# A change to a kernel

A Trainium2 kernel in Tile. Each change is traced through the code before it is run; then its result is given, and at the end why.

## The inputs

From the reference program:

~~~python
kernel_name = 'mk_perceiver_d2_seqx_r4_5b85a5'
~~~

The reference program's inputs, by name, type and shape:

~~~text
x: float32 [64, 64, 256]
ctx_1024: float32 [64, 256, 256]
mask_BxS2_ik0: int32 [64, 256]
L0_xattn_Wq: float32 [256, 256]
L0_xattn_bq: float32 [256]
L0_xattn_Wk: float32 [256, 256]
L0_xattn_bk: float32 [256]
L0_xattn_Wv: float32 [256, 256]
L0_xattn_bv: float32 [256]
L0_xattn_Wo: float32 [256, 256]
L0_xattn_bo: float32 [256]
L0_attn_context: float32 [2, 512, 192]
L0_attn_Wq: float32 [256, 1024]
L0_attn_Wk: float32 [192, 1024]
L0_attn_Wv: float32 [192, 1024]
L0_attn_Wout: float32 [1024, 256]
L0_attn_bout: float32 [256]
L0_ffn_ew: float32 [6, 3]
L0_ffn_act_w: float32 [6]
L0_ffn_We: float32 [20, 256, 256]
L0_ffn_be: float32 [20, 256]
L0_ffn_Wq: float32 [6, 256, 256]
L0_ffn_Wk: float32 [6, 256, 256]
L0_ffn_Wv: float32 [6, 256, 256]
L0_ffn_Wo: float32 [6, 256, 256]
L0_ffn_ln_g: float32 [256]
L0_ffn_ln_b: float32 [256]
L1_attn_A: float32 [16]
L1_attn_W_b: float32 [16, 256]
L1_attn_b_b: float32 [16]
L1_attn_W_c: float32 [256, 16]
L1_attn_b_c: float32 [256]
L1_attn_D: float32 [256]
L1_attn_W_t: float32 [1, 256]
L1_attn_b_t: float32 [1]
L1_attn_W_o: float32 [256, 256]
L1_attn_b_o: float32 [256]
L1_ffn_W_fc: float32 [1024, 256]
L1_ffn_b_fc: float32 [1024]
L1_ffn_A_fc: float32 [16, 256]
L1_ffn_B_fc: float32 [1024, 16]
L1_ffn_W_proj: float32 [256, 1024]
L1_ffn_b_proj: float32 [256]
L1_ffn_A_proj: float32 [16, 1024]
L1_ffn_B_proj: float32 [256, 16]
~~~

## The kernel

This version passes the check below. Parts that the changes do not touch are left out, as marked.

~~~python
import math
from contextlib import ExitStack
import concourse.bass as bass
import concourse.tile as tile
from concourse import mybir
from concourse.masks import make_identity
from concourse._compat import with_exitstack
class Event:
    def __init__(self):
        self.t = None
class Res:
    def __init__(self, n):
# ... lines 13 to 16 left out
class Sched:
# ... lines 18 to 29 left out
        self.mode, self.aware, self.change, self.stick = "PE", False, 0.0, 0.0
# ... lines 31 to 52 left out
    def rel(self, r):
        r.free.append(self.cur.ready)
    def delay(self, ns):
        self.cur.ready += ns
# ... lines 57 to 153 left out
PSUM = bass.MemoryType.PSUM
# ... lines 155 to 157 left out
def PE(n, cols=512):
    return "PE", n * PE_NS.get(cols, max(108.7, cols / 2.4))
# ... lines 160 to 163 left out
def DVE(n, ap=0):
# ... lines 165 to 172 left out
class Ctx:
    def __init__(self, tc, es):
        self.tc, self.nc, self.es = tc, tc.nc, es
# ... lines 176 to 179 left out
        cp = es.enter_context(tc.tile_pool(name="const", bufs=1))
        self.ident = cp.tile([128, 128], F32, name="ident")
# ... lines 182 to 193 left out
    def front3(self):
# ... lines 195 to 197 left out
        self.stay.append(p.tile([128, 1024], F32, name="stay3"))
# ... lines 199 to 207 left out
class Buf:
    def __init__(self, k, es, name, bufs, shape, dtype=F32, space=None, first=False, **kw):
        self.up = 1e6 if first else 0
        if space:
            kw["space"] = space
        self.pool = es.enter_context(k.tc.tile_pool(name=name, bufs=bufs, reuse_waits="tile", **kw))
        self.name, self.shape, self.dtype, self.res, self.k = name, shape, dtype, Res(bufs), k
    def get(self):
        yield self.res
        return self.pool.tile(self.shape, self.dtype, name=self.name)
    def on(self, op):
        yield op[0], op[1], self.res
        self.k.s.cur.prio -= self.up
        return self.pool.tile(self.shape, self.dtype, name=self.name)
    def rel(self):
        self.k.s.cur.prio += self.up
        self.k.s.rel(self.res)
# ... lines 225 to 237 left out
    (k.nc.vector if w == "DVE" else k.nc.gpsimd).tensor_tensor(lo, src, f(hi), ALU.subtract)
def split_ps(k, hi, lo, ps, n, bias=None, scale=None):
    nc = k.nc
    ap = bias is not None or scale is not None and not isinstance(scale, float)
    hf = f(hi) if hi.dtype == F32R else hi
    yield ACT(n, ap)
    if bias is not None:
        nc.scalar.activation(hi, ps, AF.Identity, bias=bias)
    elif scale is not None:
        nc.scalar.activation(hi, ps, AF.Copy, scale=scale)
    else:
        nc.scalar.copy(hi, ps)
    yield DVE(n, ap)
    if bias is not None:
        nc.vector.scalar_tensor_tensor(lo, ps, bias, hf, ALU.add, ALU.subtract)
    elif scale is not None:
        nc.vector.scalar_tensor_tensor(lo, ps, scale, hf, ALU.mult, ALU.subtract)
    else:
        nc.vector.tensor_tensor(lo, ps, hf, ALU.subtract)
# ... lines 257 to 264 left out
def layernorm(k, pool, xn, x, n, act=False):
    nc = k.nc
    st = pool.tile([128, n, 6], F32, name="ln_st")
    mv = pool.tile([128, n, 2], F32, name="ln_mv")
    rs = pool.tile([128, n], F32, name="ln_rs")
    for t in range(n):
        yield "DVE", 480
        nc.vector.bn_stats(st[:, t], x[:, t])
        nc.vector.bn_aggr(mv[:, t], st[:, t])
    yield "POOL", 800
    nc.gpsimd.tensor_scalar(rs, mv[:, :, 1], LN_EPS, None, ALU.add)
    nc.gpsimd.tensor_tensor(rs, rs, k.mhalf[:, :n], ALU.pow)
    if act:
        nb = mv[:, :, 0]
        yield "POOL", 500 * n
        for t in range(n):
            nc.gpsimd.tensor_scalar(nb[:, t:t + 1], nb[:, t:t + 1], rs[:, t:t + 1], -1.0, ALU.mult, ALU.mult)
    for t in range(n):
        if act:
            yield ACT(256, 1)
            nc.scalar.activation(xn[:, t], x[:, t], AF.Identity, bias=nb[:, t:t + 1], scale=rs[:, t:t + 1])
            continue
        yield "DVE", 323
        nc.vector.tensor_scalar(xn[:, t], x[:, t], mv[:, t, 0:1], rs[:, t:t + 1], ALU.subtract, ALU.mult)
def transpose_split(k, b1, hi, lo, src, n, scale=None):
    for c in range(2):
        ps = (yield from b1.on(PE(n, 128)))[:, :n * 128]
        for t in range(n):
            k.nc.tensor.transpose(ps[:, t * 128:(t + 1) * 128], src[:, t, c * 128:(c + 1) * 128], k.ident)
        yield from split_ps(k, hi[:, c], lo[:, c], ps, n * 128, scale=scale)
        b1.rel()
def load_wT(k, wp, tp, b1, name, w, n_out, n_in, perm=None):
# ... lines 297 to 321 left out
        row = tp.tile([1, n], F32, name="rowf")
# ... lines 323 to 336 left out
def load_hl(k, tp, hi, lo, dram, n, scale=None):
# ... lines 338 to 348 left out
def copy16(k, out, in_, n, dve, act):
    if (yield [("DVE", dve), ("ACT", act)]) == "ACT":
        k.nc.scalar.copy(out, in_)
    else:
        k.nc.vector.tensor_copy(out, in_)
class Ring:
    def __init__(self, tiles):
        self.tiles, self.res = list(tiles), Res(len(tiles))
    def get(self):
        yield self.res
        return self.tiles.pop(0)
    def rel(self, k, t):
        self.tiles.append(t)
        k.s.rel(self.res)
P1 = dict(xg=2, xn=2, xh=2, qm=2, cn=2, ch=2, kc=3, vv=3, mr=2, nx=3, nr=2, pT=3, ot=2, o=2, oh=2, xo=3, b1=4, t=4)
def stage1(k, x_in, x_out, ctx, ctxT, mask, wq, bq, wk, bk, wv, bv, wo, bo, beside, nu=32):
    nc, tc, s = k.nc, k.tc, k.s
    s.ahead, s.margin = 0.1, 4
    es = ExitStack()
    with es:
# ... lines 369 to 371 left out
        W = {}
        wev = {n: Event() for n in "kvqom"}
        b1 = Buf(k, es, "b1", P1["b1"], [128, 512], F32, PSUM)
# ... lines 375 to 451 left out
        xnp = Buf(k, es, "xn", P1["xn"], [128, 2, 256])
# ... lines 453 to 465 left out
        sp = pool("s1s", 6)
# ... lines 467 to 483 left out
        def qgroup(g):
            xg = yield from xp.get()
            yield Q(256)
            k.dma(xg, x_in[g * 256:(g + 1) * 256].rearrange("(t p) d -> p t d", p=128))
            xn = yield from xnp.get()
# ... lines 489 to 527 left out
        def keep(u, chl):
            cT = yield from ctp.get()
# ... lines 530 to 535 left out
        def unit(u):
            cn = yield from cnp.get()
# ... lines 538 to 563 left out
        two = [slice(32 * i, 32 * i + 2) for i in range(4)]
        def batch(u, b, o):
            g, gb = u // 2, 2 * (u % 2) + b
            q_, k_ = qm[g], kc[u]
            sc = yield from scp.on(("PR", 1350))
# ... lines 569 to 590 left out
            sc = yield from scp.on(("PR", 1350))
# ... lines 592 to 607 left out
            for c in range(2):
                yield ACT(1024, 1)
                nc.scalar.activation(pT[:, c].rearrange("p i m s -> p i (m s)"), sc[:, :, 256 * c:256 * c + 256], AF.Exp,
                                     bias=W["mc"][:, c, 2 * u + b:2 * u + b + 1], scale=0.25)
# ... lines 612 to 614 left out
            av = (yield from b1.on(("PC", 1300)))[:, 0:256].rearrange("p (a s) -> p a s", a=4)
# ... lines 616 to 626 left out
        def attend(u):
# ... lines 628 to 642 left out
            for a in range(4):
                nc.tensor.transpose(ps[:, 128 * a:128 * a + 128], o[:, a].rearrange("p b s -> p (b s)"), k.ident)
            otp.rel()
            pv = ps.rearrange("p (h d) -> p h d", d=32)
            r = sp.tile([128, 16], F32, name="r")
            on = yield from op.get()
            yield "DVE", 480
            nc.vector.reciprocal(r, pv[:, :, 16])
            nc.vector.tensor_tensor(on, pv[:, :, 0:16], r.unsqueeze(2).to_broadcast([128, 16, 16]), ALU.mult)
            b1.rel()
            ps = yield from b1.on(PE(2, 128))
            for c in range(2):
                nc.tensor.transpose(ps[:, 128 * c:128 * c + 128], on[:, 8 * c:8 * c + 8].rearrange("p h d -> p (h d)"), k.ident)
# ... lines 656 to 658 left out
            yield from split_ps(k, oh, ol, ps[:, 0:256].rearrange("p (c s) -> p c s", c=2), 256)
# ... lines 660 to 683 left out
        tp = tes.enter_context(tc.tile_pool(name="s1t", bufs=P1["t"], side="right"))
# ... lines 685 to 688 left out
P2 = dict(xn=1,xh=2,q=4,e=3,p=4,pT=4,ot=11,xo=1)
# ... lines 690 to 692 left out
    two = [view(k.stay[i], F16, "p (j l s) -> p j l s", j=2, l=2) for i in (1, 2)]
# ... lines 694 to 697 left out
def queries_of(k, b1, w, xhl, q, begun=None):
    ps = yield from b1.on(PE16(6, 512))
# ... lines 700 to 702 left out
    yield from split_ps(k, q[:, 0], q[:, 1], ps, 512, scale=2.0 ** -19)
    b1.rel()
def prepare2(k, x_in, context, wq, wk, wv, wout, bout):
    nc, tc, s = k.nc, k.tc, k.s
    es = k.es.enter_context(ExitStack())
    wp = es.enter_context(tc.tile_pool(name="s2w", bufs=1, side="right"))
    dr = es.enter_context(tc.tile_pool(name="s2d", bufs=1, space=bass.MemoryType.DRAM))
# ... lines 710 to 718 left out
    def all_(b1):
        es2 = ExitStack()
        t1 = es2.enter_context(tc.tile_pool(name="s2t1", bufs=1, side="right"))
        cT = t1.tile([128, 2, 2, 1024], F32R, name="cT")
# ... lines 723 to 729 left out
        with tc.tile_pool(name="s2t2", bufs=1, side="right") as t2p:
            cn = t2p.tile([128, 8, 192], F32, name="cn")
            yield Q(768)
            k.dma(cn, context.rearrange("b (t p) c -> p (b t) c", p=128))
            sq = t2p.tile([128, 192], F32, name="sq")
            for t in range(8):
                yield ACT(192)
                nc.scalar.activation(sq, cn[:, t], AF.Square, accum_out=mt[:, 8 + t:9 + t])
            yield DVE(8)
            nc.vector.tensor_reduce(mt[:, 0:1], mt[:, 8:16], AX.X, ALU.max)
            for t2 in range(2):
                for c, m in parts:
                    ps = yield from b1.on(PE(4, 128))
                    for t in range(4):
                        nc.tensor.transpose(ps[:m, t * 128:t * 128 + 128], cn[:, 4 * t2 + t, 128 * c:128 * c + m], k.ident)
                    cs = slice(512 * t2, 512 * t2 + 512)
                    yield from split_ps(k, cT[:m, 0, c, cs], cT[:m, 1, c, cs], ps[:m], 512)
# ... lines 747 to 760 left out
        ps = yield from b1.on(PE(1))
        nc.tensor.transpose(ps[:8, :128], mt[:, :8], k.ident)
# ... lines 763 to 766 left out
        ps = yield from b1.on(PE(1))
        nc.tensor.transpose(ps[:1, :8], m8, k.ident[:8, :8])
# ... lines 769 to 785 left out
        for i, j in ((0, 1), (1, 3), (2, 5), (5, 7)):
            nc.vector.tensor_scalar(r[:, j:j + 1], r[:, j:j + 1], 2.0 ** -15, None, ALU.mult)
            nc.vector.reciprocal(o[:, i:i + 1], r[:, j:j + 1])
# ... lines 789 to 791 left out
        ps = yield from b1.on(PE(1))
# ... lines 793 to 803 left out
        def project(lhs, rhs, scale, out):
# ... lines 805 to 807 left out
            yield from split_ps(k, t[:, 0], t[:, 1], ps, 512, scale=scale)
# ... lines 809 to 814 left out
        for h in range(8):
            ths = []
            for n in range(2):
                ns = slice(512 * n, 512 * n + 512)
                ths.append(s.spawn(project((hl, slice(h * 128, h * 128 + 128)), (cT, ns), ksc, lambda t, h=h, ns=ns: k.dma(kd[h, :, :, ns], t)), prio=s.curprio()))
# ... lines 820 to 822 left out
        for t in range(8):
            ths = []
            for n in range(2):
# ... lines 826 to 829 left out
                ths.append(s.spawn(project((cT, slice(t * 128, t * 128 + 128)), (hl, ns), vsc, out), prio=s.curprio()))
# ... lines 831 to 833 left out
        for c in range(2):
            t = yield from raw(wq, c, 128)
            yield from split_ps(k, hl[:, 0, c], hl[:, 1, c], t, 1024, scale=wqsc)
# ... lines 837 to 841 left out
        for c in range(2):
# ... lines 843 to 845 left out
            yield from split_ps(k, hl[:, c, 0], hl[:, c, 1], t, 1024, scale=wosc)
# ... lines 847 to 849 left out
        row = yield from row_hl(k, t1, t1, "bout", bout, 256)
        ps = yield from b1.on(PE(1, 256))
# ... lines 852 to 867 left out
        xn = k.stay[2].rearrange("p (t d) -> p t d", t=4)
        yield Q(512)
        k.dma(xn, x_in[0:512].rearrange("(t p) d -> p t d", p=128))
        yield from layernorm(k, k.fs, xn, xn, 4)
        yield from transpose_split(k, b1, xhl[:, 0], xhl[:, 1], xn, 4, scale=2.0 ** 11)
        for h in range(4):
            yield from queries_of(k, b1, wqs[h], xhl, qs[h])
    return dict(all=all_, kd=kd, vd=vd, qd=qd, od=od, cst=cst, bod=bod)
def stage2(k, x_in, x_out, p2, beside, ng=8):
# ... lines 877 to 879 left out
    es = ExitStack()
    with es:
# ... lines 882 to 895 left out
        b1 = Buf(k, es, "b1", 1, [128, 512], F32, PSUM, first=True)
        scp = Buf(k, es, "sc", 3, [128, 1024], F32, PSUM)
        avp = Buf(k, es, "av", 1, [128, 512], F32, PSUM)
        xnp = Buf(k, es, "xn", P2["xn"], [128, 4, 256])
        xhr = Ring([pool("xhl", 1, reuse_waits="tile").tile([128, 2, 2, 512], F16, name="xhl")])
        qr = Ring([])
# ... lines 902 to 906 left out
        sp = pool("s2s", 6)
# ... lines 908 to 915 left out
        def norm(g):
            xn = yield from xnp.get()
            yield Q(512)
            k.dma(xn, x_in[g * 512:(g + 1) * 512].rearrange("(t p) d -> p t d", p=128))
            yield from layernorm(k, sp, xn, xn, 4)
            xhl = xs[g] = yield from xhr.get()
            yield from transpose_split(k, b1, xhl[:, 0], xhl[:, 1], xn, 4, scale=2.0 ** 11)
            xnp.rel()
            s.set(xready[g])
        def tile_(g, h, qt, q, pT):
            sc = yield from scp.on(PE16(6, 512))
            qs = slice(128 * qt, 128 * qt + 128)
            for n in range(2):
                ns = slice(512 * n, 512 * n + 512)
                mm3(k, sc[:, ns], [(q[:, 0, qs], q[:, 1, qs])], [(kT[h][:, 0, ns], kT[h][:, 1, ns])])
            mx = sp.tile([128, 1], F32, name="mx")
            yield "DVE", 1220
            nc.vector.tensor_reduce(mx, sc, AX.X, ALU.max, negate=True)
# ... lines 934 to 936 left out
            rs = sp.tile([128, 1], F32, name="rs")
            yield "ACT", 1400
            nc.scalar.activation(e, sc, AF.Exp, bias=mx, scale=esc, accum_out=rs)
# ... lines 940 to 953 left out
        def queries(g, h, box):
            yield xready[g]
            if g == 0 and h < 4:
                yield begun[h - 1] if h else xready[0]
                s.set(begun[h])
                box.append(fq[h])
# ... lines 960 to 965 left out
            box.append(q)
        def head(g, h):
# ... lines 968 to 973 left out
            for q2 in range(2):
                pT = yield from ptp.get()
                pts.append(pT)
                if q2 == 1:
                    s.set(taken[8 * g + h])
                ths.append([s.spawn(tile_(g, h, 2 * q2 + i, q, pT), prio=s.curprio() + 0.1 * q2) for i in range(2)])
            av = None
            for q2 in range(2):
# ... lines 982 to 985 left out
                if av is None:
                    av = yield from avp.get()
                pT = pts[q2]
                out = av[:, 256 * q2:256 * q2 + 256]
# ... lines 990 to 1000 left out
            yield from split_ps(k, ot[:, 0], ot[:, 1], av, 512, scale=2.0 ** -14)
# ... lines 1002 to 1051 left out
NODES = 6
EDGES = []
_l = 0
for _c in range(NODES):
    _n = min(_c + 1, 5)
    EDGES.append((_l + _n - 1, _l, _l + _n // 2, _c - 1, _c - _n, _c - _n + _n // 2))
    _l += _n
RS32 = 32 ** -0.5
P3 = dict(S=4, qc=4, kc=5, vn=5, wt=8, e=2, p=1, pX=2, pT=1, b1=4, node=16)
def nodes_front(k):
    hl = [view(t, F32R, "p (l c s) -> p l c s", l=2, c=2) for t in k.F]
    two = lambda i: [view(k.stay[i], F32, "p (j c s) -> p j c s", j=2, c=2)[:, j] for j in range(2)]
    return hl[:4], hl[4:], two(3), two(0) + two(1), two(2)
def node_input(k, b1, x_in, g, x, node):
    yield Q(256)
    k.dma(x, x_in[g * 256:g * 256 + 256].rearrange("(t p) d -> p t d", p=128))
    yield from layernorm(k, k.fs, x, x, 2, act=True)
    yield from transpose_split(k, b1, node[:, 0], node[:, 1], x, 2)
def prepare3(k, x_in, ew, act_w, We, be, Wq, Wk, Wv, Wo, ln_g, ln_b):
    nc, tc, s = k.nc, k.tc, k.s
    es, es2 = k.es.enter_context(ExitStack()), ExitStack()
    wp = es.enter_context(tc.tile_pool(name="s3w", bufs=1, side="right"))
    wdr = es.enter_context(tc.tile_pool(name="s3d", bufs=1, space=bass.MemoryType.DRAM)).tile([NODES, 128, 5, 2, 512], F32R, name="wdr")
    bias = wp.tile([128, NODES, 3, 2], F32, name="bias")
    R = {}
    def all_(b1):
        if True:
            tp = es2.enter_context(tc.tile_pool(name="s3t", bufs=1, side="right"))
            sc = tp.tile([128, 24], F32, name="sc")
            for d, v in ((sc[:, 0:18], ew.rearrange("a b -> (a b)").unsqueeze(0).to_broadcast([128, 18])),
                         (sc[:, 18:24], act_w.unsqueeze(0).to_broadcast([128, 6]))):
# ... lines 1083 to 1108 left out
            def prep(c, tp):
                eq, ek, ev = EDGES[c][:3]
                e0, e1, e2, ac = sc[:, 3 * c:3 * c + 1], sc[:, 3 * c + 1:3 * c + 2], sc[:, 3 * c + 2:3 * c + 3], sc[:, 18 + c:19 + c]
                def put(j, ps=None, sb=None, scale=None):
                    o = tp.tile([128, 2, 512], F32R, name="xh")
                    if ps is not None:
                        yield from split_ps(k, o[:, 0], o[:, 1], ps, 512, scale=scale)
# ... lines 1116 to 1123 left out
                def fold(j, e, w, scale):
# ... lines 1125 to 1128 left out
                    eh = tp.tile([128, 2, 2, 256], F32R, name="eh")
                    ps = yield from b1.on(PE(4, 128))
                    for m in range(2):
                        for i in range(2):
                            nc.tensor.transpose(ps[:, 256 * m + 128 * i:256 * m + 128 * i + 128], we[:, i, 128 * m:128 * m + 128], k.ident)
                    yield from split_ps(k, flat(eh[:, 0]), flat(eh[:, 1]), ps, 512)
                    b1.rel()
                    for i in range(2):
# ... lines 1137 to 1140 left out
                        mm3(k, ps[:, 256 * i:256 * i + 256], [(eh[:, 0, m, 128 * i:128 * i + 128], eh[:, 1, m, 128 * i:128 * i + 128]) for m in range(2)],
# ... lines 1142 to 1145 left out
                yield from col(wx, bcol[:, eq], bias[:, c, 1], scale=e0)
                yield from put(0, sb=we, scale=e0)
                wx, _ = yield from fold(2, ek, Wk[c], e1)
                yield from col(wx, bcol[:, ek], bias[:, c, 2], scale=e1)
# ... lines 1150 to 1156 left out
                if c < NODES - 1:
                    yield from col(wo, bv, bias[:, c, 0], scale=ac, add=bq)
# ... lines 1159 to 1171 left out
                    r = R["row"] = wp.tile([128, 256], F32R, name="brow")
# ... lines 1173 to 1196 left out
    return dict(all=all_, wdr=wdr, bias=bias, ln=(ln_g, ln_b), R=R)
def stage3(k, x_in, x_out, p3, beside, last, ng=16):
# ... lines 1199 to 1201 left out
    wdr, bias, R = (p3[n] for n in ("wdr", "bias", "R"))
    with ExitStack() as es:
        pool = lambda name, bufs, **kw: es.enter_context(tc.tile_pool(name=name, bufs=bufs, **kw))
        wp = pool("s3r", 1, reuse_waits="tile")
        gb = wp.tile([128, 2, 256], F32, name="gb")
        vnr = Ring([wp.tile([128, 2, 8, 32], F32, name=f"vn{i}") for i in range(P3["vn"])])
        fn, fw, fx, fk, fq = nodes_front(k)
        more = lambda name, n, sh, dt=F32: [pool(f"{name}{i}", 1, reuse_waits="tile").tile(sh, dt, name=f"{name}{i}") for i in range(n)]
        wr = Ring(more("wt", P3["wt"] - 4, [128, 2, 2, 256], F32R))
        nr = Ring(more("node", P3["node"] - 4, [128, 2, 2, 256], F32R))
        b1 = Buf(k, es, "b1", P3["b1"], [128, 512], F32, PSUM)
        sc = pool("sc", 1, space=PSUM).tile([128, 4, 512], F32, name="sc")
        scr = Ring([sc[:, :, 0:256]])
        avr = Ring([sc[:, 2 * i:2 * i + 2, 256:512] for i in range(2)])
        kcr = Ring(fk + more("kc", P3["kc"] - 4, [128, 2, 256]))
        qcr = Ring(fq + more("qc", P3["qc"] - 2, [128, 2, 256]))
        k.lent = nr, kcr
        ep = Buf(k, es, "e", P3["e"], [128, 4, 4, 64])
        pp = Buf(k, es, "p", P3["p"], [128, 2, 1024], U16)
        pxp = Buf(k, es, "pX", P3["pX"], [128, 2, 8, 128], U16)
        ptp = Buf(k, es, "pT", P3["pT"], [128, 4, 2, 128])
        ctp = Buf(k, es, "cT", 2, [128, 2, 2, 256], F32R)
        xr = Ring(fx)
        xop = Buf(k, es, "xo", 4, [128, 256])
        yp = Buf(k, es, "y", 2, [128, 256])
        sp = pool("s3s", 6)
        flight, early = Res(P3["S"]), Res(0)
        waves, n = [], 0
        while n < ng:
            m = P3["S"]
            m = min(m, ng - n)
            waves.append(list(range(n, n + m)))
# ... lines 1234 to 1241 left out
        def weights():
            for w in range(len(waves)):
                for c in range(NODES):
                    for j in (2, 3, 1, 0, 4):
                        if w == c == 0 and j != 4:
                            t = fw[(2, 3, 1, 0).index(j)]
                        else:
                            t = yield from wr.get()
                            s.delay(2000)
# ... lines 1251 to 1264 left out
        def both(gens):
            ths = [s.spawn(g, prio=s.curprio()) for g in gens]
            for t in ths:
                yield t
# ... lines 1269 to 1274 left out
        def sub(g):
# ... lines 1276 to 1291 left out
            def project(c, n, j, out, m, i, done):
# ... lines 1293 to 1297 left out
                col = bias[:, c, i, m:m + 1]
                if (yield [ACT(256, 1), DVE(256, 1)]) == "ACT":
                    nc.scalar.activation(out[:, m], ps, AF.Identity, bias=col)
# ... lines 1301 to 1303 left out
            def keys(c):
# ... lines 1305 to 1317 left out
                pv, col = ps.rearrange("p (m s) -> p m s", m=2), bias[:, c, 2]
                if (yield [("ACT", 730), ("DVE", 610)]) == "ACT":
                    for m in range(2):
                        nc.scalar.activation(t[:, m], pv[:, m], AF.Identity, bias=col[:, m:m + 1])
                else:
                    nc.vector.tensor_tensor(t, pv, col.unsqueeze(2).to_broadcast([128, 2, 256]), ALU.add)
# ... lines 1324 to 1355 left out
            def attention(c, box):
# ... lines 1357 to 1359 left out
                yield "PB", 880, scr.res
                sc = scr.tiles.pop(0)
                for b in range(4):
                    bs = slice(64 * b, 64 * b + 64)
                    for m in range(2):
                        for i in range(4):
                            r = slice(32 * i, 32 * i + 32)
                            nc.tensor.matmul(sc[64 * m:64 * m + 64, i, bs], q_[r, m, bs], k_[r, m, bs], start=True, stop=True)
                qcr.rel(k, q_)
                kcr.rel(k, k_)
                sv = sc.rearrange("p i (b s) -> p i b s", b=4)
                mx = sp.tile([128, 4, 4], F32, name="mx")
# ... lines 1372 to 1375 left out
                nc.vector.tensor_tensor(e, sv, mx.unsqueeze(3).to_broadcast([128, 4, 4, 64]), ALU.subtract)
                scr.rel(k, sc)
                yield ACT(1024)
                nc.scalar.activation(e, e, AF.Exp, scale=RS32)
                sm = sp.tile([128, 4, 4], F32, name="sm")
                yield "DVE", 1470
                nc.vector.tensor_reduce(sm, e, AX.X, ALU.add)
                nc.vector.reciprocal(sm, sm)
                yield "POOL", 1950
                nc.gpsimd.tensor_tensor(e, e, sm.unsqueeze(3).to_broadcast([128, 4, 4, 64]), ALU.mult)
                p = yield from pp.get()
                eh = halves(e.rearrange("p i b s -> p (i b s)"))
                yield from both(copy16(k, p[:, h], eh[:, h], 1024, 900, 1150) for h in range(2))
                ep.rel()
                pX = yield from pxp.get()
                yield QX
                nc.sync.dma_start_transpose(pX.rearrange("p l n s -> p (l n) s"), p.rearrange("p l s -> p (l s)"))
                pp.rel()
                pT = yield from ptp.get()
                ph = halves(pT.rearrange("p i a s -> p (i a s)"))
                yield from both(copy16(k, ph[:, h], pX[:, h].rearrange("p n s -> p (n s)"), 1024, 1100, 1400) for h in range(2))
                pxp.rel()
                yield vev[c]
                vn = vs[c]
                s.delay(700)
                yield "PB", 830, avr.res
                av = avr.tiles.pop(0)
                for p in range(2):
                    for m in range(2):
                        for b in range(2):
                            for i in range(4):
                                r, c0 = slice(64 * b, 64 * b + 64), 128 * m + 64 * p
                                nc.tensor.matmul(av[32 * i:32 * i + 32, b, c0:c0 + 64], vn[r, p, 4 * m + i], pT[r, i, p, 64 * m:64 * m + 64],
                                                 start=True, stop=True, tile_position=(64 * b, 32 * i))
                ptp.rel()
                vnr.rel(k, vn)
                cT = yield from ctp.get()
                hi, lo = (cT[:, l].rearrange("p m (a b s) -> p b (m a) s", b=2, s=64) for l in range(2))
                yield from split_ps(k, hi, lo, av.rearrange("p b (n s) -> p b n s", s=64), 512)
                avr.rel(k, av)
                box.append(cT)
# ... lines 1417 to 1432 left out
            for c in range(NODES):
# ... lines 1434 to 1449 left out
                cT = box[0]
# ... lines 1451 to 1453 left out
                if c < NODES - 1:
                    nodes[c] = yield from nr.get()
                    for m in range(2):
                        ps = (yield from b1.on(PE(12, 256)))[:, 0:256]
                        ms = slice(128 * m, 128 * m + 128)
                        mm3(k, ps, [hl(w0, q, ms) for q in range(2)] + [hl(w4, q, ms) for q in range(2)],
                            [hl(nodes[n], q) for q in range(2)] + [hl(cT, q) for q in range(2)])
                        yield from split_ps(k, nodes[c][:, 0, m], nodes[c][:, 1, m], ps, 256, bias=bias[:, c, 0, m:m + 1])
# ... lines 1462 to 1467 left out
                else:
                    for p in range(2):
# ... lines 1470 to 1475 left out
                        nc.tensor.matmul(out, k.ones, R["row"], start=True, stop=False)
                        mm3(k, out, [hl(nodes[n], q, ts) for q in range(2)] + [hl(cT, q, ts) for q in range(2)],
# ... lines 1478 to 1482 left out
            for p in range(2):
                yield xrd[p]
                out = ps[:, 256 * p:256 * p + 256]
                st = sp.tile([128, 6], F32, name="st")
                mv = sp.tile([128, 2], F32, name="mv")
                rs = sp.tile([128, 1], F32, name="rs")
                nb = sp.tile([128, 1], F32, name="nb")
# ... lines 1490 to 1499 left out
                nc.scalar.activation(y, out, AF.Identity, bias=nb, scale=rs)
# ... lines 1501 to 1509 left out
        def main():
            s.spawn(weights(), prio=-1)
            for g in range(ng):
                s.spawn(sub(g), prio=10000 * wave_of[g] + 10 * (g - waves[wave_of[g]][0]))
            beside(b1)
            for i, v in enumerate(p3["ln"]):
                yield Q(128, False)
                k.dma(gb[:, i], v.unsqueeze(0).to_broadcast([128, 256]))
        s.spawn(main())
        s.run()
A4 = dict(ng=2, cn=2, cT=2, xq=1, pq=1, e=1, xn=1)
P4 = dict(tail=4, xn=3, cn=3, cT=1, xq=3, pq=3, e=3, xT=3, sm=1, g=3)
MAGIC = 12582912.0
def copy_ps(k, out, ps, n):
    if (yield [ACT(n), DVE(n)]) == "ACT":
        k.nc.scalar.copy(out, ps)
    else:
        k.nc.vector.tensor_copy(out, ps)
class Pairs:
    def __init__(self, k, es, P, x_in, ctx, ctxT, cn, cT, **kw):
        self.k, self.x_in, self.ctx, self.ctxT = k, x_in, ctx, ctxT
        self.cn, self.cT = Ring(cn), Ring(cT)
        self.pools = [Buf(k, es, n, P[n], sh, **kw) for n, sh in (("xq", [128, 2, 128]), ("pq", [128, 2, 128]), ("e", [128, 256]), ("xn", [128, 256]))]
        self.sp = es.enter_context(k.tc.tile_pool(name="s4p", bufs=4, **kw))
    def load(self, u, x):
        k = self.k
        cn = yield from self.cn.get()
        yield Q(512, False)
        k.dma(cn, self.ctx[2 * u:2 * u + 2].rearrange("b (t p) d -> p (b t) d", p=128))
        cT = yield from self.cT.get()
        yield Q(512, False)
        k.dma(cT.rearrange("p c s -> p (c s)"), self.ctxT[u])
        yield Q(128)
        k.dma(x, self.x_in[u * 128:(u + 1) * 128])
        return cn, cT
    def pair(self, b1, u, x, loaded=None):
        k, nc, sp = self.k, self.k.nc, self.sp
        xqp, pqp, ep, xnp = self.pools
        cn, cT = loaded or (yield from self.load(u, x))
        xn = yield from xnp.get()
        yield from layernorm(k, sp, xn.unsqueeze(1), x.unsqueeze(1), 1)
        xq = yield from xqp.get()
        ps = yield from b1.on(PE(2, 128))
        for c in range(2):
            nc.tensor.transpose(ps[:, 128 * c:128 * c + 128], xn[:, 128 * c:128 * c + 128], k.ident)
        xnp.rel()
        yield from copy_ps(k, xq.rearrange("p c s -> p (c s)"), ps[:, 0:256], 256)
        b1.rel()
        half = [slice(64 * b, 64 * b + 64) for b in range(2)]
        sc = (yield from b1.on(("PC", 1020)))[:, 0:256]
        for c in range(2):
            for b in range(2):
                nc.tensor.matmul(sc[half[b]], xq[:, c, half[b]], cT[:, c, 256 * b:256 * b + 256], start=c == 0, stop=c == 1, tile_position=(0, 64 * b))
        xqp.rel()
        self.cT.rel(k, cT)
        mx = sp.tile([128, 1], F32, name="mx")
        yield DVE(256)
        nc.vector.tensor_reduce(mx, sc, AX.X, ALU.max, negate=True)
        e = yield from ep.get()
        rs = sp.tile([128, 1], F32, name="rs")
        yield "AE", 480
        nc.scalar.activation(e, sc, AF.Exp, bias=mx, accum_out=rs)
        b1.rel()
        ps = yield from b1.on(PE(2, 128))
        for c in range(2):
            nc.tensor.transpose(ps[:, 128 * c:128 * c + 128], e[:, 128 * c:128 * c + 128], k.ident)
        ep.rel()
        pq = yield from pqp.get()
        yield from copy_ps(k, pq.rearrange("p c s -> p (c s)"), ps[:, 0:256], 256)
        yield DVE(1)
        nc.vector.reciprocal(rs, rs)
        b1.rel()
        av = (yield from b1.on(("PC", 1020)))[:, 0:256]
        for c in range(2):
            for b in range(2):
                nc.tensor.matmul(av[half[b]], pq[:, c, half[b]], cn[:, 2 * b + c], start=c == 0, stop=c == 1, tile_position=(0, 64 * b))
        pqp.rel()
        self.cn.rel(k, cn)
        yield DVE(256)
        nc.vector.scalar_tensor_tensor(x, av, rs, x, ALU.mult, ALU.add)
        b1.rel()
def state(k, b1, p4, xg, xT, m, hs):
    nc = k.nc
    dwo, wbt, yst, small = (p4[n] for n in ("dwo", "wbt", "yst", "small"))
    hl = lambda t, c, cs=slice(None): (t[0][:, c, cs], t[1][:, c, cs])
    wl = lambda t, c: (t[:, 0, c], t[:, 1, c])
    u, a = m
    ps = yield from b1.on(PE(6))
    mm3(k, ps[:48], [wl(wbt, c) for c in range(2)], [hl(xT, c) for c in range(2)])
    yield "AE", 575
    nc.scalar.activation(a, ps[32:48], AF.Exp, bias=small[:, 1:2], scale=-1.0)
    yield ACT(512, 1)
    nc.scalar.activation(u, ps[0:16], AF.Identity, bias=small[:, 0:1])
    b1.rel()
    yield "DVE", 3700
    nc.vector.tensor_scalar(a, a, 1.0, None, ALU.add)
    nc.vector.reciprocal(a, a)
    yield "AE", 575
    nc.scalar.activation(a, a, AF.Exp, bias=small[:, 3:4], scale=small[:, 2:3])
    yield "DVE", 700
    nc.vector.memset(a.rearrange("p (b s) -> p b s", b=8)[:, :, 0:1], 0.0)
    nc.vector.tensor_tensor_scan(u, a, u, 0.0, ALU.mult, ALU.add)
    yield ACT(512)
    nc.scalar.copy(hs[0:16], u)
    yield DVE(512)
    nc.vector.tensor_tensor(hs[32:48], u, f(hs[0:16]), ALU.subtract)
    yield ACT(512)
    nc.scalar.copy(hs[64:80], f(hs[0:16]))
    for t in range(4):
        ts = slice(128 * t, 128 * t + 128)
        ps = (yield from b1.on(PE(7, 256)))[:, 0:256]
        nc.tensor.matmul(ps, hs[:, ts], yst, start=True, stop=False)
        mm3(k, ps, [hl(xT, c, ts) for c in range(2)], [wl(dwo, c) for c in range(2)], start=False)
        yield DVE(256)
        nc.vector.tensor_tensor(xg[:, t], xg[:, t], ps, ALU.add)
        b1.rel()
def prepare4(k, x_in, ready, ctx, ctxT, A, W_b, b_b, W_c, b_c, D, W_t, b_t, W_o, b_o, W_fc, b_fc, A_fc, B_fc, W_proj, b_proj, A_proj, B_proj):
    nc, tc, s = k.nc, k.tc, k.s
    es = k.es.enter_context(ExitStack())
    wp = es.enter_context(tc.tile_pool(name="s4w", bufs=1, side="right"))
    dr = es.enter_context(tc.tile_pool(name="s4d", bufs=1, space=bass.MemoryType.DRAM))
# ... lines 1631 to 1636 left out
    small = wp.tile([16, 4], F32, name="small")
    R = {}
# ... lines 1639 to 1641 left out
    def all_(b1):
        def temporary(name):
            t = ExitStack()
            return t, t.enter_context(tc.tile_pool(name=name, bufs=1, side="right"))
        if True:
            def ssm():
# ... lines 1648 to 1654 left out
                nat = tp.tile([48, 256], F32, name="nbt")
                nc.vector.memset(nat, 0.0)
                for d, v in ((dc, D.rearrange("(c p) -> p c", p=128)), (bc, b_c.rearrange("(c p) -> p c", p=128)),
                             (wc, W_c.rearrange("(c p) n -> p c n", p=128)), (bo, b_o.rearrange("(o d) -> o d", o=1)),
                             (nat[0:16], W_b), (nat[32:48], W_t.to_broadcast([16, 256])), (small[:, 0:1], col(b_b)),
                             (small[:, 1:2], b_t.unsqueeze(0).to_broadcast([16, 1])), (small[:, 2:3], col(A))):
                    yield Q(1)
                    k.dma(d, v)
                yield "DVE", 300
                nc.vector.tensor_scalar(small[:, 3:4], small[:, 2:3], 0.01, None, ALU.mult)
                nc.vector.tensor_scalar(small[:, 2:3], small[:, 2:3], 0.99, None, ALU.mult)
                nc.vector.tensor_scalar(small[:, 1:2], small[:, 1:2], -1.0, None, ALU.mult)
                wo = tp.tile([128, 2, 256], F32, name="wof")
                yield DVE(512)
                nc.vector.tensor_tensor(wo, f(woh), f(wol), ALU.add)
                for c in range(2):
                    t = tp.tile([128, 256], F32, name="dwt")
                    yield DVEF(256)
                    nc.vector.tensor_scalar(t, wo[:, c], dc[:, c:c + 1], None, ALU.mult)
                    yield from split_sb(k, dwo[:, 0, c], dwo[:, 1, c], t, 256)
                ps = yield from b1.on(PE(2, 128))
                for c in range(2):
                    nc.tensor.transpose(ps[:, 48 * c:48 * c + 48], nat[:, 128 * c:128 * c + 128], k.ident[:48, :48])
                pv = ps[:, 0:96].rearrange("p (c n) -> p c n", c=2)
                yield from split_ps(k, wbt[:, 0], wbt[:, 1], pv, 96)
# ... lines 1680 to 1685 left out
                yield from split_ps(k, yst[0:16], yst[64:80], ps[:16, 0:256], 256)
# ... lines 1687 to 1699 left out
            def scale_of(t1, m, o):
                c = t1.tile([128, 6], F32, name="sc" + o)
# ... lines 1702 to 1713 left out
                V.reciprocal(c[:, 3:4], c[:, 0:1])
# ... lines 1715 to 1744 left out
            def weight(W, B_, A_, no, ni, out, o):
# ... lines 1746 to 1763 left out
                for r0 in range(0, no, 4):
                    n = min(4, no - r0)
                    ps = yield from b1.on(("PE", 108.7 * n))
                    for r in range(n):
                        nc.tensor.transpose(ps[:16, 128 * r:128 * r + 128], bn[:, r0 + r], k.ident)
# ... lines 1769 to 1775 left out
                nc.tensor.transpose(ps[:1, :128], v, k.ident)
# ... lines 1777 to 1788 left out
                for i, (r0, nr, c0) in enumerate(pieces):
# ... lines 1790 to 1802 left out
                    for c in range(nw // 128):
                        for r in range(nr):
                            nc.tensor.transpose(ps[:, 128 * (c * nr + r):128 * (c * nr + r) + 128], ev[:, r, 128 * c:128 * c + 128], k.ident)
                    d = t1.tile([128, 2, 512], F32R, name="d" + o)
                    yield from split_ps(k, d[:, 0], d[:, 1], ps, 512)
# ... lines 1808 to 1815 left out
            xp = es.enter_context(tc.tile_pool(name="xa", bufs=1, side="right"))
            ahead.extend(xp.tile([128, 4, 256], F32, name=f"xa{g}") for g in range(A4["ng"]))
            cn, cT = ([xp.tile(sh, F32, name=f"{n}{i}") for i in range(A4[n])] for n, sh in (("cn", [128, 4, 256]), ("cT", [128, 2, 512])))
            R["c"] = list(cn), list(cT)
            es2 = ExitStack()
            pairs = Pairs(k, es2, A4, x_in, ctx, ctxT, cn, cT, side="right")
            xg = k.stay[3].rearrange("p (t d) -> p t d", t=4)
# ... lines 1823 to 1825 left out
            def layer(g, pths):
# ... lines 1827 to 1829 left out
                for _ in range(3):
                    t3.append((yield from nodes.get()).rearrange("p l c s -> p (l c s)"))
                m = []
                for _ in range(2):
                    m.append((yield from keys.get()).rearrange("p c s -> p (c s)")[0:16])
# ... lines 1835 to 1838 left out
                xT = [t.rearrange("p (c s) -> p c s", c=2) for t in t3[:2]]
                for t in range(4):
                    yield pths[t]
                    xn = yield from pairs.pools[3].get()
                    yield from layernorm(k, pairs.sp, xn.unsqueeze(1), ahead[g][:, t].unsqueeze(1), 1)
                    ps = (yield from b1.on(PE(2, 128)))[:, 0:256]
                    for c in range(2):
                        nc.tensor.transpose(ps[:, 128 * c:128 * c + 128], xn[:, 128 * c:128 * c + 128], k.ident)
                    pairs.pools[3].rel()
                    ts = slice(128 * t, 128 * t + 128)
                    yield from split_ps(k, xT[0][:, :, ts], xT[1][:, :, ts], ps.rearrange("p (c s) -> p c s", c=2), 256)
                    b1.rel()
                yield from state(k, b1, dict(dwo=dwo, wbt=wbt, yst=yst, small=small), ahead[g], xT, m, hs)
# ... lines 1852 to 1855 left out
            def load(p):
                yield ready
                R["pre"].append((yield from pairs.load(4 * A4["ng"] + p, xg[:, p])))
            R["pre"] = []
            ths += [s.spawn(load(p), prio=s.curprio() + 100 + p) for p in range(A4["cT"])]
# ... lines 1861 to 1863 left out
    return dict(all=all_, xg=ahead, fcd=fcd, prd=prd, dwo=dwo, wbt=wbt, yst=yst, bfc=bfc, small=small, R=R)
def stage4(k, x_in, x_out, ctx, ctxT, p4, ng=8):
# ... lines 1866 to 1868 left out
    ahead = p4["xg"]
    with ExitStack() as es:
        pool = lambda name, bufs, **kw: es.enter_context(tc.tile_pool(name=name, bufs=bufs, **kw))
        wp = pool("s4r", 1, reuse_waits="tile")
        b1 = Buf(k, es, "b1", 8, [128, 512], F32, PSUM)
# ... lines 1874 to 1876 left out
        def weights():
            for i, (t, d) in enumerate(((wfc, p4["fcd"]), (wpr, p4["prd"]))):
                s.delay(8000)
                yield Q(2048)
                k.dma(t, d)
                s.set(wev[i])
        hss = [wp.tile([128, 512], F32R, name=f"hs{i}") for i in range(2)]
        for t in hss:
            nc.gpsimd.memset(f(t), 0.0)
            nc.gpsimd.memset(f(t[96:98]), 1.0)
        hsr = Ring(hss)
        xr = Ring([t.rearrange("p (t d) -> p t d", t=4) for t in (k.stay[3], *k.stay[:3])])
        xnp = Buf(k, es, "xn", P4["xn"], [128, 256])
        cn, cT = ([wp.tile(sh, F32, name=f"{n}{i}") for i in range(P4[n])] for n, sh in (("cn", [128, 4, 256]), ("cT", [128, 2, 512])))
        pairs = Pairs(k, es, P4, x_in, ctx, ctxT, cn + R["c"][0], cT + R["c"][1])
        for c, t in R["pre"]:
            for ring, v in ((pairs.cn, c), (pairs.cT, t)):
                ring.tiles.remove(v)
                ring.res.free.pop()
        xTp = Buf(k, es, "xT", P4["xT"], [128, 2, 2, 512], F32R)
        sm = Buf(k, es, "ssm", P4["sm"], [16, 2, 512])
        gp = Buf(k, es, "g", P4["g"], [128, 512])
        hid, hfree = [view(t, F32R, "p (l s) -> p l s", l=2) for t in k.F], Res(1)
        sp = pool("s4s", 6)
        hl = lambda t, c, cs=slice(None): (t[:, 0, c, cs], t[:, 1, c, cs])
        def norm(xg):
            xT = yield from xTp.get()
            pc = []
            for t in range(4):
                xn = yield from xnp.get()
                yield from layernorm(k, sp, xn.unsqueeze(1), xg[:, t].unsqueeze(1), 1)
                for c in range(2):
                    if t == 0:
                        pc.append((yield from b1.on(PE(1, 128))))
                    else:
                        yield PE(1, 128)
                    nc.tensor.transpose(pc[c][:, 128 * t:128 * t + 128], xn[:, 128 * c:128 * c + 128], k.ident)
                xnp.rel()
            for c in range(2):
                yield from split_ps(k, xT[:, 0, c], xT[:, 1, c], pc[c], 512)
                b1.rel()
            return xT
        def group(g):
            xg = ahead[g] if g < len(ahead) else (yield from xr.get())
            if g >= len(ahead):
                pre = R["pre"] + [None] * 4 if g == len(ahead) else [None] * 4
                ths = [s.spawn(pairs.pair(b1, 4 * g + p, xg[:, p], pre[p]), prio=s.curprio() + p) for p in range(4)]
                for t in ths:
                    yield t
            yield tail
            if g >= len(ahead):
                xT = yield from norm(xg)
                m = yield from sm.get()
                hs = yield from hsr.get()
                yield from state(k, b1, p4, xg, (xT[:, 0], xT[:, 1]), (m[:, 0], m[:, 1]), hs)
                sm.rel()
                hsr.rel(k, hs)
                xTp.rel()
            xT = yield from norm(xg)
# ... lines 1936 to 1938 left out
            def hidden(m):
                ps = yield from b1.on(PE(6))
                ms = slice(128 * m, 128 * m + 128)
                mm3(k, ps, [hl(wfc, c, ms) for c in range(2)], [hl(xT, c) for c in range(2)])
                gl = yield from gp.get()
                yield "AG", 575
                nc.scalar.activation(gl, ps, AF.Gelu, bias=bfc[:, m:m + 1])
# ... lines 1946 to 1955 left out
            for t in range(4):
# ... lines 1957 to 1961 left out
                nc.vector.tensor_tensor(xg[:, t], xg[:, t], ps, ALU.add)
# ... lines 1963 to 1965 left out
            k.dma(x_out[g * 512:(g + 1) * 512].rearrange("(t p) d -> p t d", p=128), xg)
            if g >= len(ahead):
                xr.rel(k, xg)
            s.rel(tail)
        tail = Res(P4['tail'])
# ... lines 1971 to 1979 left out
def perceiver_kernel(ctx: ExitStack, tc: tile.TileContext, a: dict, out: bass.AP):
# ... lines 1981 to 1984 left out
    dr = ctx.enter_context(tc.tile_pool(name="xs", bufs=1, space=bass.MemoryType.DRAM))
# ... lines 1986 to 1988 left out
    ps = {}
# ... lines 1990 to 1993 left out
        ps[4] = prepare4(k, x3, last3, a["ctx_1024"], ctxT, *g("L1_attn_", "A W_b b_b W_c b_c D W_t b_t W_o b_o"),
                         *g("L1_ffn_", "W_fc b_fc A_fc B_fc W_proj b_proj A_proj B_proj"))
        k.s.spawn(ps[4]["all"](b1), prio=9000)
    def before2(b1):
        ps[2] = prepare2(k, x1, *g("L0_attn_", "context Wq Wk Wv Wout bout"))
        ps[3] = prepare3(k, x2, *g("L0_ffn_", "ew act_w We be Wq Wk Wv Wo ln_g ln_b"))
# ... lines 2000 to 2021 left out
~~~

## The check

Each version is built for the chip and then run in the instruction-level simulator with its race detector on. The run must end, and the outputs must be finite and agree with the reference within bounds. A version can fail by a data race, a semaphore race, a deadlock, NaN or inf, wrong values, a read of memory that it has not written, or a refusal by the build. The simulator fills memory that was never written with NaN and refuses most reads of bytes that still belong to an earlier tile. Tile gives a tile its slot at its first write; tiles of one tag take their slots in the order in which the code first writes them, while other ready work may be reordered; a deadlock over slots is found when the kernel is built.

## Change 1, to the kernel above

~~~diff
--- before.py
+++ after.py
@@ -1210,9 +1210,8 @@
         wr = Ring(more("wt", P3["wt"] - 4, [128, 2, 2, 256], F32R))
         nr = Ring(more("node", P3["node"] - 4, [128, 2, 2, 256], F32R))
         b1 = Buf(k, es, "b1", P3["b1"], [128, 512], F32, PSUM)
-        sc = pool("sc", 1, space=PSUM).tile([128, 4, 512], F32, name="sc")
-        scr = Ring([sc[:, :, 0:256]])
-        avr = Ring([sc[:, 2 * i:2 * i + 2, 256:512] for i in range(2)])
+        scr = Ring([pool("sc", 1, space=PSUM).tile([128, 4, 256], F32, name="sc")])
+        avr = Ring([pool("av", 1, space=PSUM).tile([128, 2, 512], F32, name="av")[:, :, 0:256]])
         kcr = Ring(fk + more("kc", P3["kc"] - 4, [128, 2, 256]))
         qcr = Ring(fq + more("qc", P3["qc"] - 2, [128, 2, 256]))
         k.lent = nr, kcr
~~~

### Trace

1. The diff has one hunk, in `stage3`.
 - `scr`: its one entry was the view `sc[:, :, 0:256]` of a `[128, 4, 512]` F32 PSUM tile. It is now a whole `[128, 4, 256]` tile from pool "sc".
 - `avr`: it had two entries, the views `sc[:, 2i:2i+2, 256:512]`. It now has one, `[:, :, 0:256]` of a new `[128, 2, 512]` tile from pool "av".
 - The local name `sc` of `stage3` disappears.

2. PSUM space. Before, `b1` held 4 tiles of 512 × 4 = 2048 bytes, which is 4 banks, and `sc` held 4 × 2048 = 8192 bytes, another 4 banks. Now `sc` is 4 × 256 × 4 = 4096 bytes (2 banks), `av` is 2 × 512 × 4 = 4096 bytes (2 banks), and `b1` is still 4. The sum is 8 of 8 banks, so it fits.

3. Names and shapes. `attention` binds its own `sc = scr.tiles.pop(0)`, so the outer name is not needed by the printed lines. `sc.rearrange("p i (b s) -> p i b s", b=4)` splits 256 into 4 × 64 as before, and a whole tile accepts `rearrange`, as `ps.rearrange` elsewhere shows. `av.rearrange("p b (n s) -> p b n s", s=64)` sees `[128, 2, 256]`, the old shape. The shapes close.

4. Is one `avr` entry a deadlock? Units wait at `yield "PB", 830, avr.res`. The holder issues its matmuls, then takes `cT` from `ctp.get()` (2 buffers), then runs `split_ps` and `avr.rel(k, av)`. A unit that holds a `cT` has already released its `av` and goes on to the output product of that node, which in the printed lines takes `nr` and `b1`, not `avr`. A waiting `av` holder therefore waits in `ctp.get()` for units past their own `av`. With one entry the units queue more, and no cycle appears through `ctp`. The lines after `cT = box[0]` that release `ctp` are left out.

5. Placement of the score matmuls. The line is `nc.tensor.matmul(sc[64 * m:64 * m + 64, i, bs], q_[r, m, bs], k_[r, m, bs], start=True, stop=True)` with `r = slice(32 * i, 32 * i + 32)`. The operands start at partition 32i, so each `i` is a different row tile, 32 rows deep. The output byte within a partition was 2048i + 256b, which is bank i. It is now 1024i + 256b.
 - First trip (b=0, m=0): i=0 at byte 0, bank 0; i=1 at byte 1024, bank 0; i=2 at 2048, bank 1; i=3 at 3072, bank 1.
 - Middle trip (b=2, m=0): bytes 512, 1536, 2560 and 3584, the same bank pairs.
 - Last trip (b=3, m=1): i=3 ends at byte 4096, still bank 1, on partitions 64 to 127.
 Each matmul stays inside one bank.

6. Are the accumulate bits harmed by sharing? Every score matmul has `start=True, stop=True`, so each one overwrites and none adds later. Clearing the bits of the bank leaves the data in place. This closes.

7. May i=0 and i=1 run together? They are consecutive on TensorE, on row tiles 0–31 and 32–63, and both write partitions 64m to 64m+63 of bank 0. The Trainium skill's PSUM page says that different row tiles cannot access one bank at the same time, that software must keep them apart, and that two such writes into one bank × quadrant raise `PSUM_COLLISION`. The TensorE page says matmuls on distinct row groups run concurrently, starting about 4 ns apart. Queue order does not separate them, and Tile gives two TensorE instructions queue order only. No wait stands between the trips of the `i` loop, and none could come from a read, since the DVE reads only after all 32 matmuls. The pairs i=0/1 and i=2/3 meet in all eight (b, m) trips; the step from i=1 to i=2 changes bank.

8. The av matmuls under the same test. `av[32 * i:32 * i + 32, b, c0:c0 + 64]` uses `tile_position=(64 * b, 32 * i)`. Row tile b goes to byte 2048b, bank b, since the new tile keeps a 512 pitch. For a fixed b the four `i` are column tiles of one row tile, on separate quadrants, which is allowed. The two row tiles b=0 and b=1 keep separate banks. The padding of `av` to 512 keeps exactly the separation that `sc` lost.

9. Engine reads. `sc` and `av` are now separate tiles in separate banks, so DVE reads of scores no longer share a bank with av writes. Every element read is written first: 4 × 4 × 64 columns on both partition halves. No unwritten read follows.

10. Forecast: space, shapes, ring order and bits hold. The one fault is step 7, met at the first score group of stage 3 on every schedule: adjacent row tiles writing one PSUM bank with nothing ordering them. A bank conflict is the likely report, with some doubt over whether the detector models concurrent TensorE row tiles.

Verdict before the run: it fails with a data race (chance of passing: 21 in 100).

### Result

The version failed with a data race.

~~~text
PsumBankConflict: PSUM bank conflict (core 0): PE WRITE(sc_20966) and the earlier PE WRITE(sc_20966) both use PSUM bank 4, partitions 0-31, and nothing orders them: the earlier instruction is PE instruction #18563 and engine PE is only synchronized with PE instructions through #18530. PSUM collision: two Tensor Engine matmuls from different row tiles (stationary operands at SBUF partitions 0 and 32, tiling mode 32x64) write the same PSUM bank quadrant (partitions 0-63 and 0-63) without ordering. The PE array runs different row tiles of one tiling mode concurrently; on trn2 this is NRT error 1004 (PSUM_COLLISION) at 4 or more fp32 columns per matmul and silently wrong sums at 1-2 columns.
Prior Instruction I-21122 :  PE Matmult out=[dt.float32@sc_20966_set:[[1024, 64], [1, 64]]] in=[dt.float32@stay0_6157_set:[[1024, 32], [1, 64]], dt.float32@stay2_6159_set:[[1024, 32], [1, 64]]] start_tensor_calc=True stop_tensor_calc=True tile_size=(32, 64) tile_position=(0, 0) 
Current Instruction I-21123 :  PE Matmult out=[dt.float32@sc_20966_set+256:[[1024, 64], [1, 64]]] in=[dt.float32@stay0_6157_set+32768:[[1024, 32], [1, 64]], dt.float32@stay2_6159_set+32768:[[1024, 32], [1, 64]]] start_tensor_calc=True stop_tensor_calc=True tile_size=(32, 64) tile_position=(32, 0) 
~~~

## Trying a fix

Step 7 found this fault. In `sc_20966`, +256 elements is 1024 bytes, so #18563 (row tile 32, `i=1`) shares bank 4 with `i=0`. A repair needs a bank per `i`: the 512 pitch returns, `av` stays separate, and `b1` drops to 2, giving 2 + 4 + 2 = 8 banks.

~~~diff
--- before.py
+++ after.py
@@ -1058,5 +1058,5 @@
     _l += _n
 RS32 = 32 ** -0.5
-P3 = dict(S=4, qc=4, kc=5, vn=5, wt=8, e=2, p=1, pX=2, pT=1, b1=4, node=16)
+P3 = dict(S=4, qc=4, kc=5, vn=5, wt=8, e=2, p=1, pX=2, pT=1, b1=2, node=16)
 def nodes_front(k):
     hl = [view(t, F32R, "p (l c s) -> p l c s", l=2, c=2) for t in k.F]
@@ -1211,5 +1211,5 @@
         nr = Ring(more("node", P3["node"] - 4, [128, 2, 2, 256], F32R))
         b1 = Buf(k, es, "b1", P3["b1"], [128, 512], F32, PSUM)
-        scr = Ring([pool("sc", 1, space=PSUM).tile([128, 4, 256], F32, name="sc")])
+        scr = Ring([pool("sc", 1, space=PSUM).tile([128, 4, 512], F32, name="sc")[:, :, 0:256]])
         avr = Ring([pool("av", 1, space=PSUM).tile([128, 2, 512], F32, name="av")[:, :, 0:256]])
         kcr = Ring(fk + more("kc", P3["kc"] - 4, [128, 2, 256]))
~~~

Each `i` now starts at byte 2048i, so concurrent row tiles use four different banks, and the total is exactly 8. The risk is `b1=2`. `pair` can hold one `b1` tile while waiting for `pqp`, but `cn=2` admits only two pairs and the other then has a slot. The printed users release each `b1` tile before asking for another. A left-out line that holds two tiles could still deadlock, which seems unlikely. Chance of passing: 80 in 100.

The patched version passed the check.

The run confirms that the patch cures the fault: each `i` has its own bank, and `b1=2` ends without a deadlock; nothing was run on a chip. It gives up two `b1` tiles. That no left-out line holds two `b1` tiles was a guess. "#18563 (row tile 32, `i=1`)" is false: the message gives #18563 to the earlier instruction, `i=0` on row tile 0. "A repair needs a bank per `i`" is too narrow, since real ordering would also serve.

## Why change 1 failed

The deciding rule, stated by the message and by the Trainium skill's page "PSUM — Partial Sum Buffer", is that different row tiles of one tiling mode must not write one bank quadrant unordered. Before the change the 512-element pitch, 2048 bytes per `i`, protected the score lines by giving each `i` its own bank.

A chip would be harmed: each matmul writes 64 fp32 columns, and that page gives error 1004 as measured from 4 columns up. This kernel was not run on a chip.

The trace in hindsight. Step 7 decided it, resting on step 5's arithmetic, and both hold. The bank sum of step 2 and the `av` placement of step 8 hold as well.

One sentence of step 4 is too broad: a unit that holds a `cT` has not always released its `av`, since the code takes `cT` first and calls `avr.rel(k, av)` only after `split_ps`. It holds for every unit but the current `av` holder.

Step 4 rested partly on left-out lines after `cT = box[0]`. The patched version keeps the single `avr` entry and passed, so that entry causes no deadlock there. The doubt whether the detector models concurrent row tiles is settled: it does.

To carry over. When a PSUM tile's free pitch is shrunk, recompute the bank of each slice and check that matmuls whose operands start at different 32-partition row groups still write separate banks wherever their output quadrants overlap, unless something beyond queue order keeps them apart.
